# A change to a kernel

A Trainium2 kernel in Tile. Each change is traced through the code before it is run; then its result is given, and at the end why.

## The inputs

From the reference program:

~~~python
kernel_name = 'mk_xattn_ffn_d2_seqx_r8_7acc7f'
~~~

The reference program's inputs, by name, type and shape:

~~~text
x: float32 [8, 256, 128]
ctx_1024: float32 [8, 256, 128]
mask_Bx16xS2_ik1: int32 [8, 16, 256]
L0_xattn_Wq: float32 [128, 128]
L0_xattn_bq: float32 [128]
L0_xattn_Wk: float32 [128, 128]
L0_xattn_bk: float32 [128]
L0_xattn_Wv: float32 [128, 128]
L0_xattn_bv: float32 [128]
L0_ffn_W_router: float32 [128, 8]
L0_ffn_b_router: float32 [8]
L0_ffn_W1: float32 [8, 128, 512]
L0_ffn_b1: float32 [8, 512]
L0_ffn_W2: float32 [8, 512, 128]
L0_ffn_b2: float32 [8, 128]
L1_xattn_w_q: float32 [1024, 128]
L1_xattn_w_k: float32 [1024, 128]
L1_xattn_w_v: float32 [1024, 128]
L1_xattn_w_o: float32 [128, 1024]
L1_ffn_W_gate: float32 [128, 8]
L1_ffn_Wg: float32 [8, 128, 352]
L1_ffn_Wu: float32 [8, 128, 352]
L1_ffn_Wd: float32 [8, 352, 128]
~~~

## The kernel

This version passes the check below.

~~~python
import math
from contextlib import ExitStack
import concourse.bass as bass
import concourse.tile as tile
from concourse import mybir
from concourse.bass import ts
from concourse.masks import make_identity
from concourse._compat import with_exitstack
F32 = mybir.dt.float32
I32 = mybir.dt.int32
BF16 = mybir.dt.bfloat16
AF = mybir.ActivationFunctionType
ALU = mybir.AluOpType
AX = mybir.AxisListType
P = 128
B = 8
S = 256
QT = S // P
D = 128
H = 16
DK0 = 8
DK1 = 64
E = 8
FF0 = 512
FF1 = 352
G = 512
GT = G // P
NG = B * S // G
T = B * S
NT = T // P
NJ = (2 * T + E * (P - 1)) // P
ROW = D + 2
XT = T + P
NX = E * XT + E * P
NEG = -1.0e9
HUGE = 1.0e30
HH = H // 2
NS = QT * HH
LAG = 15
NC = H * DK1 // P
NU = NC // 2
NPART = 3
R_MASK = NPART * NPART * DK0
R_MAX = R_MASK + 2
R_ALL = R_MAX + NPART
VP = 32
EPS = 1e-5
CH0 = [(c * P, P) for c in range(FF0 // P)]
CH1 = [(c, min(P, FF1 - c)) for c in range(0, FF1, P)]
@with_exitstack
def kernel_body(
    ctx: ExitStack,
    tc: tile.TileContext,
    x: bass.AP,
    ctxT: bass.AP,
    hash_k: bass.AP,
    hash_q: bass.AP,
    wq0: bass.AP,
    wk0: bass.AP,
    bq0: bass.AP,
    bk0: bass.AP,
    wv0: bass.AP,
    bv0: bass.AP,
    wr0: bass.AP,
    br0: bass.AP,
    w1: bass.AP,
    b1: bass.AP,
    w2: bass.AP,
    b2: bass.AP,
    wq1: bass.AP,
    wk1: bass.AP,
    wv1: bass.AP,
    wo1: bass.AP,
    wr1: bass.AP,
    wg: bass.AP,
    wu: bass.AP,
    wd: bass.AP,
    out: bass.AP,
):
    nc = tc.nc
    cst = ctx.enter_context(tc.tile_pool(name="cst", bufs=1))
    kv = ctx.enter_context(tc.tile_pool(name="kv", bufs=2))
    wk = ctx.enter_context(tc.tile_pool(name="wk", bufs=2))
    sm = ctx.enter_context(tc.tile_pool(name="sm", bufs=2))
    dp = ctx.enter_context(tc.tile_pool(name="dp", bufs=3, space=bass.MemoryType.DRAM))
    dr = ctx.enter_context(tc.tile_pool(name="dr", bufs=1, space=bass.MemoryType.DRAM))
    ps = ctx.enter_context(tc.tile_pool(name="ps", bufs=2, space=bass.MemoryType.PSUM))
    ET = mybir.EngineType
    ctx.enter_context(tc.manual_schedule(engines={ET.PE, ET.Activation, ET.DVE, ET.SP}))
    def bank(tag, name, dt=F32):
        return ps.tile([P, 512 * 4 // mybir.dt.size(dt)], dt, tag=tag, name=name, bufs=1 if tag in ("pv", "y") else 2)
    writes = {}
    def after(dma, key):
        for w in writes.get(key, ()):
            tc.add_manual_dep(
                dma.ins, w.ins.name,
                mybir.DependencyInfo(mybir.DependencyClass.Sync, mybir.DependencyReason.DATA),
                reason="rows by index",
            )
        return dma
    def free(key, dma):
        tc.declare_no_dep(dma.ins, group=key, reason="disjoint rows")
        tc.add_to_no_dep_group(key, dma.ins)
        writes.setdefault(key, []).append(dma)
    side = []
    def tick():
        for g in list(side):
            if next(g, side) is side:
                side.remove(g)
    def drain():
        while side:
            tick()
    def load(shape, src, name, dt=F32, pool=cst, tag=None, bufs=None, eng=nc.sync):
        t = pool.tile(shape, dt, tag=tag or name, name=name, bufs=bufs)
        eng.dma_start(out=t, in_=src)
        return t
    xb = [cst.tile([P, QT, D], F32, tag=f"x{b}", name=f"x{b}") for b in range(B)]
    xt = [xb[i // QT][:, i % QT, :] for i in range(NT)]
    ct = [cst.tile([P, S], F32, tag=f"c{b}", name=f"c{b}") for b in range(B)]
    def load_x(b):
        nc.sync.dma_start(out=xb[b], in_=x[ts(b, S), :].rearrange("(t p) d -> p t d", p=P))
    def load_c(b):
        nc.sync.dma_start(out=ct[b], in_=ctxT[:, ts(b, S)])
    brow = wk.tile([1, 2, D], F32, tag="xnT4", name="brow", bufs=1)
    with nc.allow_non_contiguous_dma(reason="two rows of biases, once"):
        for i, src in enumerate((bq0, bk0)):
            nc.scalar.dma_start(
                out=brow[:, i, :].rearrange("o (d g j) -> o d g j", d=DK0, g=4),
                in_=src.rearrange("(o j z) g -> o z g j", o=1, z=32)[:, :DK0],
            )
    load_x(0)
    wq0_pad = load([P, 4, P], wq0, "wq0p", pool=wk, tag="g2", bufs=5)
    load_c(0)
    wk0_pad = load([P, 4, P], wk0, "wk0p", pool=wk, tag="g2", bufs=5)
    mask_sb = load([P, S], hash_k.rearrange("b (h s) -> (b h) s", s=S), "mask", dt=I32, pool=wk, tag="ns", bufs=4)
    load_x(1)
    load_c(1)
    wv0_sb = load([P, D], wv0, "wv0")
    bv0_sb = load([P, D], bv0.to_broadcast([P, D]), "bv0")
    load_x(2)
    load_c(2)
    wr0_sb = cst.tile([P, E], F32, tag="wr0", name="wr0")
    br0_sb = cst.tile([P, E], F32, tag="br0", name="br0")
    b2_sb = cst.tile([E, D], F32, tag="b2", name="b2")
    wr1_sb = cst.tile([P, E], F32, tag="wr1", name="wr1")
    w2_sb = cst.tile([P, E, len(CH0), D], F32, tag="w2", name="w2")
    wq1_sb = cst.tile([P, H * DK1], F32, tag="wq1", name="wq1")
    wk1_sb = cst.tile([P, H * DK1], F32, tag="wk1", name="wk1")
    wv1_sb = cst.tile([P, H * DK1], F32, tag="wv1", name="wv1")
    wo1_sb = cst.tile([P, NC, D], F32, tag="wo1", name="wo1")
    wa0 = dr.tile([E, D, FF0 + len(CH0)], F32, tag="wa0", name="wa0")
    wa1 = dr.tile([E, D, 2 * FF1], F32, tag="wa1", name="wa1")
    def put(out, in_):
        return lambda: nc.sync.dma_start(out=out, in_=in_)
    w1s = [put(wa0[e, :, :FF0], w1[e]) for e in range(E)]
    w2s = [put(w2_sb[:, e], w2[e].rearrange("(c p) d -> p c d", p=P)) for e in range(E)]
    w1s += [
        put(t[:, ts(c, 512)], src[:, ts(c, 512)])
        for c in range(2) for t, src in ((wk1_sb, wk1), (wv1_sb, wv1), (wq1_sb, wq1))
    ]
    w1s.append(put(wo1_sb, wo1.rearrange("(c p) d -> p c d", p=P)))
    later = [put(wr0_sb, wr0), put(br0_sb, br0.to_broadcast([P, E])), put(b2_sb, b2), put(wr1_sb, wr1)]
    for b in range(3, B):
        later += [lambda b=b: load_x(b), lambda b=b: load_c(b)] + w1s[:3] + w2s[:1]
        del w1s[:3], w2s[:1]
    later += w2s + w1s
    def load_packed():
        for e in range(E):
            for i, src in enumerate((wg, wu)):
                nc.sync.dma_start(out=wa1[e, :, i * FF1 : (i + 1) * FF1], in_=src[e])
                yield
    def load_later():
        for f in later:
            f()
            yield
            yield
        with nc.allow_non_contiguous_dma(reason="rows of four biases, once"):
            nc.sync.dma_start(out=wa0[:, :, FF0:], in_=b1.rearrange("p (e c) -> e p c", e=E))
        yield
        b2q = cst.tile([E, NPART, D], BF16, tag="b2q", name="b2q")
        b2r = wk.tile([E, D], F32, tag="xT", name="b2r", bufs=3)
        nc.vector.tensor_copy(b2q[:, 0, :], b2_sb)
        nc.vector.tensor_tensor(b2r, b2_sb, b2q[:, 0, :], ALU.subtract)
        nc.vector.tensor_copy(b2q[:, 1, :], b2r)
        nc.vector.tensor_tensor(b2q[:, 2, :], b2r, b2q[:, 1, :], ALU.subtract)
        yield
        for i in range(NPART):
            nc.sync.dma_start(out=b2p[i : i + 1, :], in_=b2q[:, i, :])
        for i in range(2):
            yield
            t = wk.tile([P, E, ROW], I32, tag="rows", name=f"blank{i}")
            nc.gpsimd.memset(t, 0)
            nc.gpsimd.iota(t[:, :, D : D + 1], pattern=[[P, E]], base=2 * T + i * E * P, channel_multiplier=1)
            yield
            yield
            for to in ((xs[0][E * XT :, :], xs[1][E * XT :, :]), (blank,))[i]:
                nc.sync.dma_start(out=to.rearrange("(k p) w -> p k w", p=P), in_=t.bitcast(F32))
    ident = cst.tile([P, P], F32, tag="ident", name="ident")
    make_identity(nc, ident)
    one = cst.tile([1, 1], F32, tag="one", name="one")
    nc.gpsimd.memset(one, 1.0)
    mhalf = cst.tile([P, GT], F32, tag="mhalf", name="mhalf")
    nc.gpsimd.memset(mhalf, -0.5)
    minus1 = cst.tile([P, GT], F32, tag="minus1", name="minus1")
    nc.gpsimd.memset(minus1, -1.0)
    ident_b = cst.tile([P, P], BF16, tag="identb", name="identb")
    nc.vector.tensor_copy(ident_b, ident)
    wq0_sb = cst.tile([P, D], F32, tag="wq0", name="wq0")
    wk0_sb = cst.tile([P, D], F32, tag="wk0", name="wk0")
    b2p = cst.tile([NPART, E * D], BF16, tag="b2p", name="b2p")
    xs = [dr.tile([NX, ROW], F32, tag=f"xs{l}", name=f"xs{l}") for l in range(2)]
    ys = [dr.tile([2 * T + 2 * E * P, D], F32, tag=f"ys{l}", name=f"ys{l}") for l in range(2)]
    blank = dr.tile([E * P, ROW], F32, tag="blank", name="blank")
    q9s, k9s, v0s = [], [], []
    for i in range(3):
        q9s.append(kv.tile([P, H, S], BF16, tag="q9", name=f"q9_{i}", bufs=3))
        k9s.append(kv.tile([P, H, S], BF16, tag="k9", name=f"k9_{i}", bufs=3))
    for i in range(4):
        v0s.append(kv.tile([P, QT, H, VP], F32, tag="v1", name=f"v0_{i}", bufs=4))
    ones = cst.tile([P, P], BF16, tag="ones", name="ones")
    upper = cst.tile([P, P], BF16, tag="upper", name="upper")
    dest = cst.tile([P, NT, 2], I32, tag="dest", name="dest")
    tile_no = cst.tile([P, 1], F32, tag="tno", name="tno")
    full = cst.tile([P, E, NT], F32, tag="full", name="full")
    upto = cst.tile([P, E, E], F32, tag="upto", name="upto")
    tri = cst.tile([P, S], F32, tag="tri", name="tri")
    rev = cst.tile([P, GT, E], F32, tag="rev", name="rev")
    taken = [cst.tile([P, NT + 1, E], F32, tag=f"tk{l}", name=f"tk{l}") for l in range(2)]
    minus = cst.tile([H, S], BF16, tag="minus", name="minus")
    nc.gpsimd.memset(minus, -1.0)
    def for_maxima(i):
        for r in range(R_MAX, R_ALL):
            nc.sync.dma_start(out=k9s[i][r : r + 1, :, :], in_=minus)
    def buffers(i):
        nc.gpsimd.memset(v0s[i], 0.0)
        nc.gpsimd.memset(v0s[i][:, :, :, DK0 : DK0 + 1], 1.0)
    def constants():
        nc.gpsimd.memset(v0s[3], 0.0)
        nc.gpsimd.memset(v0s[3][:, :, :, DK0 : DK0 + 1], 1.0)
        nc.gpsimd.memset(ones, 1.0)
        nc.gpsimd.affine_select(
            out=upper, in_=ones, pattern=[[1, P]], compare_op=ALU.is_gt, fill=0.0,
            base=0, channel_multiplier=-1,
        )
        nc.gpsimd.iota(dest, pattern=[[2 * P, NT], [P, 2]], base=0, channel_multiplier=1)
        nc.gpsimd.iota(tile_no, pattern=[[0, 1]], base=0, channel_multiplier=1, allow_small_or_imprecise_dtypes=True)
        nc.gpsimd.iota(
            full, pattern=[[XT, E], [P, NT]], base=0, channel_multiplier=0, allow_small_or_imprecise_dtypes=True
        )
        yield
        nc.gpsimd.memset(upto, 1.0)
        nc.gpsimd.affine_select(
            out=upto, in_=upto, pattern=[[1, E], [-1, E]], compare_op=ALU.is_ge, fill=0.0,
            base=0, channel_multiplier=0,
        )
        nc.gpsimd.memset(tri, 0.0)
        nc.gpsimd.affine_select(
            out=tri[:, P:], in_=tri[:, P:], pattern=[[-1, P]], compare_op=ALU.is_ge,
            fill=-HUGE, base=0, channel_multiplier=1,
        )
        for e in range(E):
            nc.gpsimd.memset(rev[:, :, e : e + 1], float(E - e))
        for l in range(2):
            nc.gpsimd.tensor_copy(taken[l][:, 0, :], full[:, :, 0])
        yield
    def norm_T(tiles, name, rows=None):
        n = len(tiles)
        mv = sm.tile([P, GT, 2], F32, tag="mv", name=f"mv{name}", bufs=3)
        for i, t in enumerate(tiles):
            st = sm.tile([P, 6], F32, tag="bn", name=f"st{name}_{i}", bufs=3)
            nc.vector.bn_stats(out=st, in_=t)
            nc.vector.bn_aggr(out=mv[:, i, :], in_=st)
            if i == 1 and n > 2:
                yield
        ve = sm.tile([P, GT], F32, tag="ve", name=f"ve{name}", bufs=3)
        nc.vector.tensor_scalar(ve[:, :n], mv[:, :n, 1], EPS, None, ALU.add)
        rs = sm.tile([P, GT], F32, tag="rs", name=f"rs{name}", bufs=3)
        nc.gpsimd.tensor_tensor(rs[:, :n], ve[:, :n], mhalf[:, :n], ALU.pow)
        yield
        yield
        xns = []
        for i, t in enumerate(tiles):
            if rows is None:
                xn = sm.tile([P, D], F32, tag="xn", name=f"xn{name}_{i}", bufs=4)
                to = xn
            else:
                xn = rows[:, i, 0, :D]
                to, t = rows[:, i, :, :D], t.unsqueeze(1).to_broadcast([P, 2, D])
            nc.vector.tensor_scalar(to, t, mv[:, i, 0:1], rs[:, i : i + 1], ALU.subtract, ALU.mult)
            xns.append(xn)
            if i == 1 and n > 2:
                yield
        yield
        pt = bank("pt", f"np{name}")
        for i, xn in enumerate(xns):
            nc.tensor.transpose(pt[:, ts(i, P)], xn, ident)
        xnT = wk.tile([P, n * P], F32, tag=f"xnT{n}", name=f"xnT{name}", bufs=2 if n == QT else 1)
        nc.scalar.copy(xnT, pt[:, : n * P])
        yield
        return xnT
    c0 = [{} for _ in range(B)]
    def prep0(b):
        q9, k9, v = q9s[b % 3], k9s[b % 3], v0s[b % 4]
        xnT = yield from norm_T(xt[b * QT : (b + 1) * QT], f"a{b}")
        pq = bank("pt", f"pq0_{b}")
        nc.tensor.matmul(pq[:, :S], lhsT=wq0_sb, rhs=xnT, start=True, stop=True)
        nc.tensor.matmul(pq[:, S:], lhsT=wk0_sb, rhs=ct[b], start=True, stop=True)
        f = wk.tile([P, 2, S], F32, tag="g2", name=f"qk{b}", bufs=5)
        nc.scalar.activation(f[:, 0, :], pq[:, :S], AF.Identity, bias=bqk[:, 0:1], scale=1.0 / math.sqrt(DK0))
        nc.scalar.activation(f[:, 1, :], pq[:, S:], AF.Identity, bias=bqk[:, 1:2])
        yield
        part = wk.tile([P, NPART, 2, S], BF16, tag="pT", name=f"part{b}")
        rest = wk.tile([P, 2, S], F32, tag="g2", name=f"rest{b}", bufs=5)
        eng = nc.vector if b < 2 else nc.gpsimd
        eng.tensor_copy(part[:, 0], f)
        eng.tensor_tensor(rest, f, part[:, 0], ALU.subtract)
        eng.tensor_copy(part[:, 1], rest)
        eng.tensor_tensor(part[:, 2], rest, part[:, 1], ALU.subtract)
        yield
        pv = bank("pt", f"pvp0_{b}")
        for t in range(QT):
            nc.tensor.matmul(pv[:, ts(t, D)], lhsT=ct[b][:, ts(t, P)], rhs=wv0_sb, start=True, stop=True)
        nc.vector.tensor_tensor(
            v[:, :, :, :DK0],
            pv[:, : QT * D].rearrange("p (t h d) -> p t h d", t=QT, d=DK0),
            bv0_sb.rearrange("p (h d) -> p h d", d=DK0).unsqueeze(1).to_broadcast([P, QT, H, DK0]),
            ALU.add,
        )
        yield
        for _ in range(6 if b >= 2 else 0):
            yield
        for t, k in ((q9, 0), (k9, 2)):
            for i in range(2):
                nc.sync.dma_start(
                    out=t[R_MASK + i : R_MASK + i + 1, :, :], in_=mrow[b * H : (b + 1) * H, k + i, :]
                )
            yield
        rows = dp.tile([2, R_MASK, H, S], BF16, tag="rows", name=f"rows{b}")
        for n, by in ((0, "(i j d) h s -> j (d h) i s"), (1, "(i j d) h s -> i (d h) j s")):
            to = rows[n].rearrange(by, i=NPART, j=NPART)
            eng = nc.scalar if b == 0 and n == 1 else nc.sync
            for i in range(NPART):
                eng.dma_start(out=to[i], in_=part[:, :, n, :])
                if b > 1 and i:
                    yield
        nc.sync.dma_start(out=q9[:R_MASK, :, :], in_=rows[0])
        nc.sync.dma_start(out=k9[:R_MASK, :, :], in_=rows[1])
        yield
    def scores(b, i):
        if i == 0:
            c0[b]["mx"] = sm.tile([P, QT, H], F32, tag="mx", name=f"mx{b}", bufs=3)
        u, qt = divmod(i, QT)
        sc = bank("sc", f"sc{b}_{i}").rearrange("p (h s) -> p h s", s=S)
        for k in range(2):
            h = 2 * u + k
            nc.tensor.matmul(
                sc[:, k, :], lhsT=q9s[b % 3][:R_MAX, h, ts(qt, P)], rhs=k9s[b % 3][:R_MAX, h, :],
                start=True, stop=True,
            )
        nc.vector.tensor_reduce(c0[b]["mx"][:, qt, 2 * u : 2 * u + 2], sc, AX.X, ALU.max)
    def maxima(b, hf):
        mx = c0[b]["mx"][:, :, ts(hf, HH)]
        m3 = sm.tile([P, QT, NPART, HH], BF16, tag="m3", name=f"m3_{b}_{hf}")
        rest = sm.tile([P, QT, HH], F32, tag="mrest", name=f"mrest{b}_{hf}")
        nc.vector.tensor_copy(m3[:, :, 0, :], mx)
        nc.vector.tensor_tensor(rest, mx, m3[:, :, 0, :], ALU.subtract)
        nc.vector.tensor_copy(m3[:, :, 1, :], rest)
        nc.vector.tensor_tensor(m3[:, :, 2, :], rest, m3[:, :, 1, :], ALU.subtract)
        yield
        pm = bank("pt", f"pm{b}_{hf}", BF16)
        for qt in range(QT):
            nc.tensor.transpose(
                pm[: NPART * HH, ts(qt, P)], m3[:, qt].rearrange("p r h -> p (r h)"), ident_b
            )
        mT = sm.tile([NPART * HH, S], BF16, tag="mT", name=f"mT{b}_{hf}")
        nc.scalar.copy(mT, pm[: NPART * HH, :S])
        yield
        for r in range(NPART):
            nc.sync.dma_start(
                out=q9s[b % 3][R_MAX + r : R_MAX + r + 1, ts(hf, HH), :], in_=mT[ts(r, HH), :]
            )
        yield
    def probs(b, h):
        st = bank("st", f"st{b}_{h}")
        for t in range(QT):
            nc.tensor.matmul(
                st[:, ts(t, S)], lhsT=k9s[b % 3][:R_ALL, h, ts(t, P)], rhs=q9s[b % 3][:R_ALL, h, :],
                start=True, stop=True,
            )
        if h % 4 == 0:
            c0[b][h // 4] = wk.tile([P, 4, QT, S], F32, tag="pr", name=f"pT0_{b}_{h}", bufs=3)
        pT = c0[b][h // 4][:, h % 4]
        nc.scalar.activation(pT.rearrange("p t s -> p (t s)"), st, AF.Exp)
    def values0(b, g):
        if g % 2 == 0:
            c0[b]["o"] = bank(("pv", "y")[g // 2], f"o0_{b}_{g}").rearrange("p (g s) -> p g s", s=S)
        for t in range(QT):
            for j in range(4):
                h = 4 * g + j
                nc.tensor.matmul(
                    c0[b]["o"][32 * j : 32 * j + VP, g % 2, :], lhsT=v0s[b % 4][:, t, h, :],
                    rhs=c0[b][g][:, j, t, :], start=(t == 0), stop=(t == QT - 1),
                )
    def finish0(b, hf):
        o = c0[b]["o"].rearrange("p g s -> p (g s)")
        oT = wk.tile([P, 2, S], F32, tag="g2", name=f"oT0_{b}_{hf}", bufs=5)
        nc.scalar.copy(oT.rearrange("p g s -> p (g s)"), o)
        yield
        pt = bank("pt", f"po0_{b}_{hf}")
        for t in range(QT):
            for i in range(2):
                nc.tensor.transpose(pt[:, ts(2 * t + i, P)], oT[:, i, ts(t, P)], ident)
        o = pt.rearrange("p (a z) -> p a z", z=VP)
        rd = sm.tile([P, H], F32, tag="rd", name=f"rd{b}_{hf}")
        nc.vector.reciprocal(rd, o[:, :, DK0])
        on = sm.tile([P, H, DK0], F32, tag="on", name=f"on{b}_{hf}")
        nc.vector.tensor_tensor(on, o[:, :, :DK0], rd.unsqueeze(2).to_broadcast([P, H, DK0]), ALU.mult)
        yield
        w = HH * DK0
        xi = xb[b][:, :, ts(hf, w)]
        nc.vector.tensor_tensor(xi, xi, on.rearrange("p (t h) d -> p t (h d)", t=QT), ALU.add)
    def route(l, t0, GT, eng=nc.vector):
        name = f"{l}_{t0}"
        wr, br = ((wr0_sb, br0_sb), (wr1_sb, None))[l]
        tiles = slice(t0, t0 + GT)
        rows = wk.tile([P, G // P, 2, ROW], F32, tag="rows", name=f"rows{name}")[:, :GT]
        nc.gpsimd.tensor_copy(rows[:, :, :, D].bitcast(I32), dest[:, tiles, :])
        xnT = yield from norm_T(xt[tiles], f"r{name}", rows)
        pl = bank("pt", f"pl{name}")
        for i in range(GT):
            nc.tensor.matmul(pl[:, ts(i, E)], lhsT=xnT[:, ts(i, P)], rhs=wr, start=True, stop=True)
        def s8(tag):
            return sm.tile([P, GT, E], F32, tag=tag + str(GT), name=f"{tag}{name}", bufs=1)
        def s1(tag):
            return sm.tile([P, GT], F32, tag=tag + str(GT), name=f"{tag}{name}", bufs=1)
        def over(t):
            return t.unsqueeze(2).to_broadcast([P, GT, E])
        lg = s8("lg")
        logits = pl[:, : GT * E].rearrange("p (t e) -> p t e", e=E)
        if br is None:
            nc.vector.tensor_copy(lg, logits)
        else:
            nc.vector.tensor_tensor(lg, logits, br.unsqueeze(1).to_broadcast([P, GT, E]), ALU.add)
        oh = sm.tile([P, 2, GT, E], F32, tag=f"oh{GT}", name=f"oh{name}", bufs=1)
        def first_max(src, k):
            m, cand, c = s1(f"m{k}"), s8(f"ca{k}"), s1(f"c{k}")
            nc.vector.tensor_reduce(m, src, AX.X, ALU.max)
            nc.vector.tensor_tensor(cand, src, over(m), ALU.is_equal)
            nc.vector.tensor_tensor(cand, cand, rev[:, :GT], ALU.mult)
            nc.vector.tensor_reduce(c, cand, AX.X, ALU.max)
            nc.vector.tensor_tensor(oh[:, k], rev[:, :GT], over(c), ALU.is_equal)
            return m
        m1 = first_max(lg, 0)
        yield
        rest = s8("rest")
        nc.vector.scalar_tensor_tensor(rest, oh[:, 0], -HUGE, lg, ALU.mult, ALU.add)
        m2 = first_max(rest, 1)
        both = sm.tile([P, GT, E], BF16, tag=f"both{GT}", name=f"both{name}")
        eng.tensor_tensor(both, oh[:, 0], oh[:, 1], ALU.add)
        d, ex = s1("d"), s1("ex")
        eng.tensor_tensor(d, m2, m1, ALU.subtract)
        nc.scalar.activation(ex, d, AF.Exp)
        yield
        pr = bank("pt", f"pr{name}")[:, : 2 * GT * E].rearrange("p (a t e) -> p a t e", a=2, e=E)
        for a, m in enumerate((upper, ones)):
            nc.tensor.matmul(
                pr[:, a].rearrange("p t e -> p (t e)"), lhsT=m, rhs=both.rearrange("p t e -> p (t e)"),
                start=True, stop=True,
            )
        if eng is nc.gpsimd:
            seen = sm.tile([P, 2, GT, E], F32, tag=f"seen{GT}", name=f"seen{name}", bufs=1)
            nc.scalar.copy(seen, pr)
            pr = seen
        for i in range(GT):
            k = t0 + i
            eng.tensor_tensor(taken[l][:, k + 1, :], taken[l][:, k, :], pr[:, 1, i, :], ALU.add)
        rank = s8("rank")
        eng.tensor_tensor(rank, pr[:, 0], taken[l][:, tiles, :], ALU.add)
        slot = sm.tile([P, 2, GT, E], F32, tag=f"slot{GT}", name=f"slot{name}", bufs=1)
        eng.tensor_tensor(slot, oh, rank.unsqueeze(1).to_broadcast([P, 2, GT, E]), ALU.mult)
        at = sm.tile([P, 2, GT], F32, tag=f"at{GT}", name=f"at{name}", bufs=1)
        if eng is nc.vector:
            eng.tensor_reduce(at, slot, AX.X, ALU.add)
        else:
            for n in (4, 2, 1):
                to = at.unsqueeze(3) if n == 1 else slot[:, :, :, :n]
                eng.tensor_tensor(to, slot[:, :, :, :n], slot[:, :, :, n : 2 * n], ALU.add)
        ati = sm.tile([P, 2, GT], I32, tag=f"ati{GT}", name=f"ati{name}", bufs=2)
        eng.tensor_copy(ati, at)
        eng.tensor_scalar(d, ex, 1.0, None, ALU.add)
        if eng is nc.vector:
            eng.reciprocal(rows[:, :, 0, D + 1], d)
        else:
            eng.tensor_tensor(rows[:, :, 0, D + 1], d, minus1[:, :GT], ALU.pow)
        eng.tensor_tensor(rows[:, :, 1, D + 1], ex, rows[:, :, 0, D + 1], ALU.mult)
        for i in range(GT):
            for k in range(2):
                to = bass.IndirectOffsetOnAxis(ap=ati[:, k, i : i + 1], axis=0)
                free(
                    f"xs{l}",
                    nc.gpsimd.indirect_dma_start(
                        out=xs[l][:, :], out_offset=to, in_=rows[:, i, k, :], in_offset=None
                    ),
                )
    def table(l):
        n = taken[l][:, NT, :]
        last = sm.tile([P, E], I32, tag="last", name=f"last{l}")
        nc.vector.tensor_copy(last, n)
        has = sm.tile([P, E, NT], F32, tag="has", name=f"has{l}", bufs=1)
        nc.vector.tensor_tensor(has, n.unsqueeze(2).to_broadcast([P, E, NT]), full, ALU.is_gt)
        nt = sm.tile([P, E], F32, tag="nt", name=f"nt{l}")
        nc.vector.tensor_reduce(nt, has, AX.X, ALU.add)
        cum = sm.tile([P, E, E], F32, tag="cum", name=f"cum{l}", bufs=1)
        nc.vector.tensor_tensor(cum, nt.unsqueeze(1).to_broadcast([P, E, E]), upto, ALU.mult)
        end = sm.tile([P, E], F32, tag="end", name=f"end{l}")
        nc.vector.tensor_reduce(end, cum, AX.X, ALU.add)
        past = sm.tile([P, 2, E], F32, tag="past", name=f"past{l}")
        nc.vector.tensor_scalar(past[:, 0, :], end, tile_no, None, ALU.is_le)
        nc.vector.tensor_tensor(past[:, 1, :], past[:, 0, :], nt, ALU.mult)
        ek = sm.tile([P, 2], F32, tag="ek", name=f"ek{l}")
        nc.vector.tensor_reduce(ek, past, AX.X, ALU.add)
        k = sm.tile([P, 2], F32, tag="k", name=f"k{l}")
        nc.vector.tensor_scalar(k[:, 0:1], ek[:, 1:2], tile_no, -float(P), ALU.subtract, ALU.mult)
        tab = sm.tile([P, 2], I32, tag="tab", name=f"tab{l}")
        nc.vector.scalar_tensor_tensor(tab[:, 1:2], ek[:, 0:1], float(XT), k[:, 0:1], ALU.mult, ALU.add)
        nc.vector.tensor_scalar(tab[:, 0:1], ek[:, 0:1], float(E - 1), None, ALU.min)
        for i in range(E):
            eng = (nc.sync, nc.scalar)[i % 2]
            row = eng.value_load(last[0:1, i : i + 1], min_val=0, max_val=NX - P)
            free(f"xs{l}", eng.dma_start(out=xs[l][bass.ds(row, P), :], in_=blank[ts(i, P), :]))
        return tab
    def experts(l, tab):
        ch = (CH0, CH1)[l]
        w2nd = second[l].rearrange("p e c d -> p (e c d)")
        regs, tiles = {}, {}
        def look_up(j):
            def get(i, eng, hi):
                return nc.values_load(
                    tab[j : j + 1, i : i + 1], engines=(eng,), min_val=0, max_val=hi,
                    skip_runtime_bounds_check_because="table() keeps it in range for any counts",
                )
            e, row, pe = get(0, ET.SP, E - 1), get(1, ET.SP, NX - P), get(0, ET.PE, E - 1)
            regs[j] = (e, row, pe)
        def fetch(j):
            e, row, _ = regs[j]
            xj = wk.tile([P, ROW], F32, tag="xj", name=f"xj{l}_{j}", bufs=10)
            after(nc.sync.dma_start(out=xj, in_=xs[l][bass.ds(row, P), :]), f"xs{l}")
            src = (wa0, wa1)[l]
            if j % 2 == 0:
                tiles["w"] = wk.tile([P, 2, 2 * FF1], F32, tag="pr", name=f"wj{l}_{j}", bufs=3)
            wj = tiles["w"][:, j % 2, : src.shape[2]]
            nc.sync.dma_start(out=wj, in_=src[bass.ds(e, 1), :, :].rearrange("o p w -> p (o w)"))
            tiles[j] = {"x": xj, "w": wj}
        def flip(j):
            pt = bank("pt", f"px{l}_{j}")[:, :P]
            nc.tensor.transpose(pt, tiles[j]["x"][:, :D], ident)
            xT = wk.tile([P, P], F32, tag="xT", name=f"xT{l}_{j}", bufs=3)
            (nc.vector.tensor_copy if l == 0 else nc.scalar.copy)(xT, pt)
            tiles[j]["xT"] = xT
        def hidden(j):
            xT, wj = tiles[j]["xT"], tiles[j]["w"]
            if l == 0:
                hs, phs = [], []
                for z in range(2):
                    hs.append(wk.tile([P, 2, P], F32, tag="g2", name=f"h{l}_{j}_{z}", bufs=5))
                    phs.append(bank(("sc", "st")[z], f"ph{l}_{j}_{z}"))
                    for i in range(2):
                        o = (2 * z + i) * P
                        nc.tensor.matmul(phs[z][:, ts(i, P)], lhsT=wj[:, o : o + P], rhs=xT, start=True, stop=True)
                for i in range(2):
                    bias = [wj[:, FF0 + c : FF0 + c + 1] for c in (i, 2 + i)]
                    nc.scalar.activation(hs[0][:, i, :], phs[0][:, ts(i, P)], AF.Relu, bias=bias[0])
                    nc.vector.tensor_scalar(hs[1][:, i, :], phs[1][:, ts(i, P)], bias[1], 0.0, ALU.add, ALU.max)
                tiles[j]["h"] = [hs[c // 2][:, c % 2, :] for c in range(len(ch))]
                return
            h = wk.tile([P, len(ch), P], F32, tag="g2", name=f"h{l}_{j}", bufs=5)
            ph = bank("sc", f"ph{l}_{j}")
            for c, (o, n) in enumerate(ch):
                nc.tensor.matmul(ph[:n, ts(c, P)], lhsT=wj[:, o : o + n], rhs=xT, start=True, stop=True)
            pu = bank("st", f"pu{l}_{j}")
            for c, (o, n) in enumerate(ch):
                nc.tensor.matmul(pu[:n, ts(c, P)], lhsT=wj[:, FF1 + o : FF1 + o + n], rhs=xT, start=True, stop=True)
            k, n = len(ch) - 1, ch[-1][1]
            s = wk.tile([P, len(ch), P], F32, tag="ns", name=f"s{l}_{j}", bufs=4)
            for part, cols in ((slice(0, P), slice(0, k)), (slice(0, n), slice(k, k + 1))):
                a = slice(cols.start * P, cols.stop * P)
                nc.scalar.activation(s[part, cols, :].rearrange("p c s -> p (c s)"), ph[part, a], AF.Silu)
                nc.vector.tensor_tensor(
                    h[part, cols, :].rearrange("p c s -> p (c s)"),
                    s[part, cols, :].rearrange("p c s -> p (c s)"), pu[part, a], ALU.mult,
                )
            tiles[j]["h"] = [h[:, c, :] for c in range(len(ch))]
        def result(j):
            t = tiles.pop(j)
            e = regs.pop(j)[2]
            y = bank(("y", "pv")[j % 2], f"y{l}_{j}")[:, :D]
            if l == 0:
                nc.tensor.matmul(y, lhsT=ones[:NPART, :], rhs=b2p[:, bass.ds(e * D, D)], start=True, stop=False)
            for c, (o, n) in enumerate(ch):
                nc.tensor.matmul(
                    y, lhsT=t["h"][c][:n, :], rhs=w2nd[:n, bass.ds(e * (len(ch) * D) + c * D, D)],
                    start=(l == 1 and c == 0), stop=(c == len(ch) - 1),
                )
            yj = wk.tile([P, D], F32, tag="yj", name=f"yj{l}_{j}", bufs=3)
            nc.vector.tensor_scalar(yj, y, t["x"][:, D + 1 : D + 2], None, ALU.mult)
            to = bass.IndirectOffsetOnAxis(ap=t["x"][:, D : D + 1].bitcast(I32), axis=0)
            free(f"ys{l}", nc.gpsimd.indirect_dma_start(out=ys[l][:, :], out_offset=to, in_=yj, in_offset=None))
        ahead = 4
        for j in range(ahead):
            look_up(j)
        for j in range(ahead):
            fetch(j)
        flip(0)
        for j in range(NJ + 1):
            if j + ahead < NJ:
                look_up(j + ahead)
            if j < NJ:
                hidden(j)
            if j + 1 < NJ:
                flip(j + 1)
            if j >= 1:
                result(j - 1)
            if j + ahead < NJ:
                fetch(j + ahead)
            tick()
    def combine(l, b):
        tag, bufs = ("pr", 3) if l == 1 or b < 2 else ("xnT4", 1)
        y = wk.tile([P, QT, 2, D], F32, tag=tag, name=f"yy{l}_{b}", bufs=bufs)
        src = ys[l][ts(b, 2 * S), :].rearrange("(a p) d -> p a d", p=P)
        after(nc.sync.dma_start(out=y.rearrange("p t k d -> p (t k) d"), in_=src), f"ys{l}")
        yield
        eng = nc.gpsimd if l == 1 and b % 3 == 2 else nc.vector
        eng.tensor_tensor(y[:, :, 0, :], y[:, :, 0, :], y[:, :, 1, :], ALU.add)
        eng.tensor_tensor(xb[b], xb[b], y[:, :, 0, :], ALU.add)
        if l == 1:
            nc.sync.dma_start(out=out[ts(b, S), :].rearrange("(t p) d -> p t d", p=P), in_=xb[b])
    c1 = [{} for _ in range(B)]
    def project(b, w, which):
        c = c1[b]
        pb = bank("pt", f"p{which}1_{b}_{w}")
        if which == "v":
            hf, t = divmod(w, 2)
            if t == 0:
                c["v", hf] = kv.tile([P, QT, 512], F32, tag="v1", name=f"v1_{b}_{hf}", bufs=4)
            nc.tensor.matmul(pb, lhsT=ct[b][:, ts(t, P)], rhs=wv1_sb[:, ts(hf, 512)], start=True, stop=True)
            nc.vector.tensor_copy(c["v", hf][:, t, :], pb)
            return
        if w == 0:
            c[which] = kv.tile([P, NC, S], F32, tag=which + "9", name=f"{which}1_{b}", bufs=3)
        for i in range(2):
            wt, src = (wk1_sb, ct[b]) if which == "k" else (wq1_sb, c["xnT"])
            nc.tensor.matmul(pb[:, ts(i, S)], lhsT=wt[:, ts(2 * w + i, P)], rhs=src, start=True, stop=True)
        to = c[which][:, 2 * w : 2 * w + 2, :].rearrange("p c s -> p (c s)")
        if which == "k":
            nc.vector.tensor_copy(to, pb)
        else:
            nc.scalar.activation(to, pb, AF.Copy, scale=1.0 / math.sqrt(DK1))
    def enter1(b):
        yield from combine(0, b)
        c1[b]["xnT"] = yield from norm_T(xt[b * QT : (b + 1) * QT], f"b{b}")
    def keys_values(b):
        for w in range(NU):
            project(b, w, "k")
            yield
            project(b, w, "v")
            yield
    units = [{} for _ in range(B * NU)]
    def scores1(k):
        b, w = divmod(k, NU)
        u = units[k]
        u["s"] = {}
        for a in range(2):
            c = 2 * w + a
            for r in range(2):
                u["s"][a, r] = bank(("sc", "st")[a], f"s1_{k}_{a}_{r}")
            for qt, n in ((1, S), (0, P)):
                for r in range(2):
                    rows = slice(DK1 * r, DK1 * (r + 1))
                    nc.tensor.matmul(
                        u["s"][a, r][:, (1 - qt) * S : (1 - qt) * S + n],
                        lhsT=c1[b]["q"][rows, c, ts(qt, P)], rhs=c1[b]["k"][rows, c, :n],
                        start=True, stop=True,
                    )
        u["sum"] = sm.tile([P, 8], F32, tag="sum", name=f"sum{k}", bufs=4)
        u["p"] = wk.tile([P, 4, S + P], F32, tag="pr", name=f"p1_{k}", bufs=3)
    def least(k, i):
        u = units[k]
        s = u["s"][divmod(i, 2)]
        ns = wk.tile([P, S + P], F32, tag="ns", name=f"ns{k}_{i}", bufs=4)
        nm = sm.tile([P, 2], F32, tag="nm", name=f"nm{k}_{i}", bufs=4)
        for a, (o, n) in enumerate(((0, S), (S, P))):
            nc.vector.tensor_tensor_reduce(
                out=ns[:, o : o + n], in0=s[:, o : o + n], in1=tri[:, S - n :], scale=-1.0, scalar=3.0e38,
                op0=ALU.add, op1=ALU.min, accum_out=nm[:, a : a + 1],
            )
        u["n", i] = (ns, nm)
    def exps(k, i):
        u = units[k]
        ns, nm = u.pop(("n", i))
        p = u["p"][:, i, :]
        for a, (o, n) in enumerate(((0, S), (S, P))):
            nc.scalar.activation(
                p[:, o : o + n], ns[:, o : o + n], AF.Exp, bias=nm[:, a : a + 1], scale=-1.0,
                accum_out=u["sum"][:, 2 * i + a : 2 * i + a + 1],
            )
    def normalise(k):
        u = units[k]
        rd = sm.tile([P, 8], F32, tag="rd1", name=f"rd1_{k}", bufs=2)
        nc.vector.reciprocal(rd, u["sum"])
        rd = rd.rearrange("p (i a) -> p i a", a=2)
        for a, (o, n) in enumerate(((0, S), (S, P))):
            p = u["p"][:, :, o : o + n]
            nc.gpsimd.tensor_tensor(p, p, rd[:, :, a : a + 1].to_broadcast([P, 4, n]), ALU.mult)
    def flip1(k, z):
        u = units[k]
        if z == 0:
            u["pT"] = wk.tile([P, 12, P], F32, tag="pT", name=f"pT1_{k}", bufs=2)
        pt = bank("pt", f"pt1_{k}_{z}")
        for n in range(4):
            i, m = divmod(4 * z + n, 3)
            nc.tensor.transpose(pt[:, ts(n, P)], u["p"][:, i, (S, 0, P)[m] :][:, :P], ident)
        to = u["pT"][:, 4 * z : 4 * z + 4, :].rearrange("p a q -> p (a q)")
        (nc.vector.tensor_copy if z == 1 else nc.scalar.copy)(to, pt)
    def values1(k):
        b, w = divmod(k, NU)
        u = units[k]
        o = bank("pv", f"o1_{k}").rearrange("p (a s) -> p a s", s=S)
        v = c1[b]["v", w // 2]
        for a in range(2):
            for t in range(QT):
                for r in range(2):
                    i = 2 * a + r
                    cols = ts(4 * (w % 2) + i, DK1)
                    pT = u["pT"][:, 3 * i + 2 * t : 3 * i + 2 + t, :].rearrange("p a q -> p (a q)")
                    nc.tensor.matmul(
                        o[DK1 * r : DK1 * (r + 1), a, t * P :], lhsT=v[:, t, cols], rhs=pT,
                        start=(t == 0), stop=True, skip_group_check=True,
                    )
        oT = wk.tile([P, 2, S], F32, tag="g2", name=f"oT1_{k}", bufs=5)
        nc.vector.tensor_copy(oT.rearrange("p a s -> p (a s)"), o.rearrange("p a s -> p (a s)"))
        c1[b].setdefault("oT", []).append(oT)
    def output(b, qt):
        y = bank("y", f"y1_{b}_{qt}")[:, :D]
        for c in range(NC):
            nc.tensor.matmul(
                y, lhsT=c1[b]["oT"][c // 2][:, c % 2, ts(qt, P)], rhs=wo1_sb[:, c, :],
                start=(c == 0), stop=(c == NC - 1),
            )
        xi = xt[b * QT + qt]
        nc.vector.tensor_tensor(xi, y, xi, ALU.add)
    def attention1():
        n = B * NU
        for k in range(n + 4):
            b, w = divmod(k, NU)
            here, flips = k < n, 0 <= k - 2 < n
            if here:
                scores1(k)
                if w == NU - 2 and b + 3 < B:
                    side.append(enter1(b + 3))
            if 0 <= k - 1 < n:
                normalise(k - 1)
            nxt = b + 1 < B and here
            for z in range(3):
                if flips:
                    flip1(k - 2, z)
                if here:
                    least(k, z)
                if nxt:
                    project(b + 1, w, "kvq"[z])
                if here:
                    exps(k, z)
            bo, wo = divmod(k - 6, NU)
            tick()
            if here:
                least(k, 3)
            if 0 <= bo < B and wo in (0, 1):
                output(bo, wo)
                if wo == 1 and (bo % 2 == 1 or bo == B - 2) and bo + 1 < B:
                    m = QT if bo == B - 2 else GT
                    side.append(route(1, QT * (bo + 1) - m, m))
            if flips:
                values1(k - 2)
            if here:
                exps(k, 3)
    for t, pad in ((wq0_sb, wq0_pad), (wk0_sb, wk0_pad)):
        nc.gpsimd.tensor_copy(
            t.rearrange("p (d h) -> p h d", h=H),
            pad.rearrange("p g (j z) -> p (g j) z", z=32)[:, :, :DK0],
        )
    bqk = cst.tile([P, 2], F32, tag="bqk", name="bqk")
    pb = bank("pt", "pb")
    for i in range(2):
        nc.tensor.matmul(pb[:, i : i + 1], lhsT=brow[:, i, :], rhs=one, start=True, stop=True)
    nc.vector.tensor_scalar(bqk[:, 0:1], pb[:, 0:1], 1.0 / math.sqrt(DK0), None, ALU.mult)
    nc.vector.tensor_copy(bqk[:, 1:2], pb[:, 1:2])
    mrow = wk.tile([P, 4, S], BF16, tag="ns", name="mrow", bufs=4)
    first = prep0(0)
    next(first)
    next(first)
    next(first)
    nc.vector.tensor_scalar(mrow[:, 0, :], mask_sb, NEG, None, ALU.mult)
    nc.vector.tensor_scalar(mrow[:, 1, :], mask_sb, -NEG, NEG, ALU.mult, ALU.add)
    nc.vector.tensor_scalar(mrow[:, 2, :], mask_sb, -1.0, 1.0, ALU.mult, ALU.add)
    nc.vector.tensor_copy(mrow[:, 3, :], mask_sb)
    side.append(first)
    tick()
    tick()
    for i in range(3):
        buffers(i)
    tick()
    side.append(prep0(1))
    drain()
    for i in range(3):
        for_maxima(i)
    side += [constants(), load_later()]
    for n in range(NS * B + LAG + 24):
        b, i = divmod(n, NS)
        if n < NS * B:
            scores(b, i)
        if 0 <= n - LAG < H * B:
            probs(*divmod(n - LAG, H))
        g, r = divmod(n - LAG - 5, 4)
        if r == 0 and 0 <= g < 4 * B:
            values0(*divmod(g, 4))
            if g % 2:
                side.append(finish0(g // 4, g % 4 // 2))
        if i in (HH, 0) and HH <= n <= NS * B:
            side.append(maxima((n - 1) // NS, 1 if i == 0 else 0))
        if i == 2 and b + 2 < B:
            side.append(prep0(b + 2))
        if i == 6 and b in (3, 5, 7):
            side.append(route(0, 2 * (b - 3), GT, nc.gpsimd))
        if n == NS * B + 6:
            side.append(route(0, NT - 2 * QT, QT))
        if n == NS * B + 8:
            side.append(keys_values(0))
        tick()
    second = {0: w2_sb}
    side.append(route(0, NT - QT, QT))
    drain()
    experts(0, table(0))
    second[1] = cst.tile([P, E, len(CH1), D], F32, tag="w2", name="wd")
    side += [enter1(0), enter1(1)]
    drain()
    for w in range(NU):
        project(0, w, "q")
    side.append(enter1(2))
    tick()
    tick()
    side.append(load_packed())
    for c, (o, m) in enumerate(CH1):
        nc.sync.dma_start(out=second[1][:m, :, c, :], in_=wd[:, o : o + m, :].rearrange("e p d -> p e d"))
    attention1()
    side.append(route(1, NT - QT, QT))
    drain()
    experts(1, table(1))
    for b in range(B):
        side.append(combine(1, b))
    drain()
def _layout(inputs):
    import numpy as np
    a = {k: np.asarray(v) for k, v in inputs.items()}
    def heads0(w):
        t = np.zeros((D, 4, 4, 32), w.dtype)
        t[..., :DK0] = w.T.reshape(D, 4, 4, DK0)
        return t.reshape(D, 4, P)
    def bias0(v):
        t = np.zeros((4, 32, 4), v.dtype)
        t[:, :DK0, :] = v.reshape(4, 4, DK0).transpose(1, 2, 0)
        return t.reshape(P, 4)
    mask = a["mask_Bx16xS2_ik1"]
    laid = {
        "x": a["x"].reshape(B * S, D),
        "ctxT": a["ctx_1024"].reshape(B * S, D).T,
        "hash_k": mask.reshape(B, H * S),
        "hash_q": mask.reshape(B, H, QT, P).transpose(3, 0, 2, 1).reshape(P, B * QT * H),
        "wq0": heads0(a["L0_xattn_Wq"]),
        "wk0": heads0(a["L0_xattn_Wk"]),
        "bq0": bias0(a["L0_xattn_bq"]),
        "bk0": bias0(a["L0_xattn_bk"]),
        "wv0": a["L0_xattn_Wv"].T,
        "bv0": a["L0_xattn_bv"].reshape(1, D),
        "wr0": a["L0_ffn_W_router"],
        "br0": a["L0_ffn_b_router"].reshape(1, E),
        "w1": a["L0_ffn_W1"],
        "b1": a["L0_ffn_b1"].reshape(E, FF0 // P, P).transpose(2, 0, 1).reshape(P, -1),
        "w2": a["L0_ffn_W2"],
        "b2": a["L0_ffn_b2"],
        "wq1": a["L1_xattn_w_q"].T,
        "wk1": a["L1_xattn_w_k"].T,
        "wv1": a["L1_xattn_w_v"].T,
        "wo1": a["L1_xattn_w_o"].T,
        "wr1": a["L1_ffn_W_gate"],
        "wg": a["L1_ffn_Wg"],
        "wu": a["L1_ffn_Wu"],
        "wd": a["L1_ffn_Wd"],
    }
    return {k: np.ascontiguousarray(v) for k, v in laid.items()}
def kernel(**inputs):
    import concourse.bacc as _bacc
    from concourse.bass_utils import run_bass_kernel_spmd as _run
    nc = _bacc.Bacc("TRN2", target_bir_lowering=False, num_devices=1)
    arrays, args = {}, []
    for name, v in _layout(inputs).items():
        arrays[f"in_{name}"] = v
        args.append(nc.dram_tensor(f"in_{name}", v.shape, mybir.dt.from_np(v.dtype), kind="ExternalInput").ap())
    args.append(nc.dram_tensor("out_0", (B * S, D), F32, kind="ExternalOutput").ap())
    with tile.TileContext(nc) as tc:
        kernel_body(tc, *args)
    r = _run(nc, [arrays], core_ids=[0])
    return r.results[0]["out_0"].reshape(B, S, D)
~~~

## The check

Each version is built for the chip and then run in the instruction-level simulator with its race detector on. The run must end, and the outputs must be finite and agree with the reference within bounds. A version can fail by a data race, a semaphore race, a deadlock, NaN or inf, wrong values, a read of memory that it has not written, or a refusal by the build. The simulator fills memory that was never written with NaN and refuses most reads of bytes that still belong to an earlier tile. Tile gives a tile its slot at its first write; tiles of one tag take their slots in the order in which the code first writes them, while other ready work may be reordered; a deadlock over slots is found when the kernel is built.

## Change 1, to the kernel above

~~~diff
--- before.py
+++ after.py
@@ -87,7 +87,11 @@
     ps = ctx.enter_context(tc.tile_pool(name="ps", bufs=2, space=bass.MemoryType.PSUM))
     ET = mybir.EngineType
     ctx.enter_context(tc.manual_schedule(engines={ET.PE, ET.Activation, ET.DVE, ET.SP}))
+    third = ["pt", "pt", "y"]
     def bank(tag, name, dt=F32):
+        if tag == "any":
+            third.append(third.pop(0))
+            tag = third[-1]
         return ps.tile([P, 512 * 4 // mybir.dt.size(dt)], dt, tag=tag, name=name, bufs=1 if tag in ("pv", "y") else 2)
     writes = {}
     def after(dma, key):
@@ -107,6 +111,15 @@
         for g in list(side):
             if next(g, side) is side:
                 side.remove(g)
+    turn = []
+    def one_by_one(g):
+        def run():
+            while turn:
+                yield from turn[0]
+                turn.pop(0)
+        turn.append(g)
+        if len(turn) == 1:
+            side.append(run())
     def drain():
         while side:
             tick()
@@ -207,7 +220,8 @@
     nc.vector.tensor_copy(ident_b, ident)
     wq0_sb = cst.tile([P, D], F32, tag="wq0", name="wq0")
     wk0_sb = cst.tile([P, D], F32, tag="wk0", name="wk0")
-    b2p = cst.tile([NPART, E * D], BF16, tag="b2p", name="b2p")
+    b2p = cst.tile([P, E * D], BF16, tag="b2p", name="b2p")
+    nc.gpsimd.memset(b2p, 0.0)
     xs = [dr.tile([NX, ROW], F32, tag=f"xs{l}", name=f"xs{l}") for l in range(2)]
     ys = [dr.tile([2 * T + 2 * E * P, D], F32, tag=f"ys{l}", name=f"ys{l}") for l in range(2)]
     blank = dr.tile([E * P, ROW], F32, tag="blank", name="blank")
@@ -232,8 +246,10 @@
         for r in range(R_MAX, R_ALL):
             nc.sync.dma_start(out=k9s[i][r : r + 1, :, :], in_=minus)
     def buffers(i):
-        nc.gpsimd.memset(v0s[i], 0.0)
-        nc.gpsimd.memset(v0s[i][:, :, :, DK0 : DK0 + 1], 1.0)
+        nc.vector.memset(v0s[i], 0.0)
+        nc.vector.memset(v0s[i][:, :, :, DK0 : DK0 + 1], 1.0)
+    for i in range(3):
+        buffers(i)
     def constants():
         nc.gpsimd.memset(v0s[3], 0.0)
         nc.gpsimd.memset(v0s[3][:, :, :, DK0 : DK0 + 1], 1.0)
@@ -335,12 +351,21 @@
                     out=t[R_MASK + i : R_MASK + i + 1, :, :], in_=mrow[b * H : (b + 1) * H, k + i, :]
                 )
             yield
+        if b == 0:
+            queues = [nc.sync, nc.scalar, nc.sync, nc.scalar, nc.gpsimd]
+            for i in range(NPART):
+                for j in range(NPART):
+                    r = (i * NPART + j) * DK0
+                    for n, t in ((0, q9), (1, k9)):
+                        queues.append(queues.pop(0))
+                        queues[-1].dma_start(out=t[r : r + DK0, :, :], in_=part[:, (i, j)[n], n, :])
+            yield
+            return
         rows = dp.tile([2, R_MASK, H, S], BF16, tag="rows", name=f"rows{b}")
         for n, by in ((0, "(i j d) h s -> j (d h) i s"), (1, "(i j d) h s -> i (d h) j s")):
             to = rows[n].rearrange(by, i=NPART, j=NPART)
-            eng = nc.scalar if b == 0 and n == 1 else nc.sync
             for i in range(NPART):
-                eng.dma_start(out=to[i], in_=part[:, :, n, :])
+                nc.sync.dma_start(out=to[i], in_=part[:, :, n, :])
                 if b > 1 and i:
                     yield
         nc.sync.dma_start(out=q9[:R_MASK, :, :], in_=rows[0])
@@ -456,9 +481,9 @@
         nc.vector.scalar_tensor_tensor(rest, oh[:, 0], -HUGE, lg, ALU.mult, ALU.add)
         m2 = first_max(rest, 1)
         both = sm.tile([P, GT, E], BF16, tag=f"both{GT}", name=f"both{name}")
-        eng.tensor_tensor(both, oh[:, 0], oh[:, 1], ALU.add)
+        nc.vector.tensor_tensor(both, oh[:, 0], oh[:, 1], ALU.add)
         d, ex = s1("d"), s1("ex")
-        eng.tensor_tensor(d, m2, m1, ALU.subtract)
+        nc.vector.tensor_tensor(d, m2, m1, ALU.subtract)
         nc.scalar.activation(ex, d, AF.Exp)
         yield
         pr = bank("pt", f"pr{name}")[:, : 2 * GT * E].rearrange("p (a t e) -> p a t e", a=2, e=E)
@@ -495,6 +520,8 @@
         eng.tensor_tensor(rows[:, :, 1, D + 1], ex, rows[:, :, 0, D + 1], ALU.mult)
         for i in range(GT):
             for k in range(2):
+                if eng is nc.gpsimd:
+                    yield
                 to = bass.IndirectOffsetOnAxis(ap=ati[:, k, i : i + 1], axis=0)
                 free(
                     f"xs{l}",
@@ -595,7 +622,7 @@
             e = regs.pop(j)[2]
             y = bank(("y", "pv")[j % 2], f"y{l}_{j}")[:, :D]
             if l == 0:
-                nc.tensor.matmul(y, lhsT=ones[:NPART, :], rhs=b2p[:, bass.ds(e * D, D)], start=True, stop=False)
+                nc.tensor.matmul(y, lhsT=ones, rhs=b2p[:, bass.ds(e * D, D)], start=True, stop=False)
             for c, (o, n) in enumerate(ch):
                 nc.tensor.matmul(
                     y, lhsT=t["h"][c][:n, :], rhs=w2nd[:n, bass.ds(e * (len(ch) * D) + c * D, D)],
@@ -637,7 +664,7 @@
     c1 = [{} for _ in range(B)]
     def project(b, w, which):
         c = c1[b]
-        pb = bank("pt", f"p{which}1_{b}_{w}")
+        pb = bank("any" if b else "pt", f"p{which}1_{b}_{w}")
         if which == "v":
             hf, t = divmod(w, 2)
             if t == 0:
@@ -710,12 +737,13 @@
         rd = rd.rearrange("p (i a) -> p i a", a=2)
         for a, (o, n) in enumerate(((0, S), (S, P))):
             p = u["p"][:, :, o : o + n]
-            nc.gpsimd.tensor_tensor(p, p, rd[:, :, a : a + 1].to_broadcast([P, 4, n]), ALU.mult)
+            eng = nc.vector if k == B * NU - 1 and a == 1 else nc.gpsimd
+            eng.tensor_tensor(p, p, rd[:, :, a : a + 1].to_broadcast([P, 4, n]), ALU.mult)
     def flip1(k, z):
         u = units[k]
         if z == 0:
             u["pT"] = wk.tile([P, 12, P], F32, tag="pT", name=f"pT1_{k}", bufs=2)
-        pt = bank("pt", f"pt1_{k}_{z}")
+        pt = bank("any", f"pt1_{k}_{z}")
         for n in range(4):
             i, m = divmod(4 * z + n, 3)
             nc.tensor.transpose(pt[:, ts(n, P)], u["p"][:, i, (S, 0, P)[m] :][:, :P], ident)
@@ -740,7 +768,7 @@
         nc.vector.tensor_copy(oT.rearrange("p a s -> p (a s)"), o.rearrange("p a s -> p (a s)"))
         c1[b].setdefault("oT", []).append(oT)
     def output(b, qt):
-        y = bank("y", f"y1_{b}_{qt}")[:, :D]
+        y = bank("pv", f"y1_{b}_{qt}")[:, :D]
         for c in range(NC):
             nc.tensor.matmul(
                 y, lhsT=c1[b]["oT"][c // 2][:, c % 2, ts(qt, P)], rhs=wo1_sb[:, c, :],
@@ -759,6 +787,11 @@
                     side.append(enter1(b + 3))
             if 0 <= k - 1 < n:
                 normalise(k - 1)
+            bo, wo = divmod(k - 6, NU)
+            if 0 <= bo < B and wo in (0, 1):
+                output(bo, wo)
+                if wo == 1 and bo + 1 < B:
+                    one_by_one(route(1, QT * bo, QT))
             nxt = b + 1 < B and here
             for z in range(3):
                 if flips:
@@ -769,19 +802,14 @@
                     project(b + 1, w, "kvq"[z])
                 if here:
                     exps(k, z)
-            bo, wo = divmod(k - 6, NU)
             tick()
             if here:
                 least(k, 3)
-            if 0 <= bo < B and wo in (0, 1):
-                output(bo, wo)
-                if wo == 1 and (bo % 2 == 1 or bo == B - 2) and bo + 1 < B:
-                    m = QT if bo == B - 2 else GT
-                    side.append(route(1, QT * (bo + 1) - m, m))
             if flips:
                 values1(k - 2)
             if here:
                 exps(k, 3)
+            tick()
     for t, pad in ((wq0_sb, wq0_pad), (wk0_sb, wk0_pad)):
         nc.gpsimd.tensor_copy(
             t.rearrange("p (d h) -> p h d", h=H),
@@ -805,8 +833,6 @@
     side.append(first)
     tick()
     tick()
-    for i in range(3):
-        buffers(i)
     tick()
     side.append(prep0(1))
     drain()
@@ -829,14 +855,14 @@
         if i == 2 and b + 2 < B:
             side.append(prep0(b + 2))
         if i == 6 and b in (3, 5, 7):
-            side.append(route(0, 2 * (b - 3), GT, nc.gpsimd))
+            one_by_one(route(0, 2 * (b - 3), GT, nc.gpsimd))
         if n == NS * B + 6:
-            side.append(route(0, NT - 2 * QT, QT))
+            one_by_one(route(0, NT - 2 * QT, QT))
         if n == NS * B + 8:
             side.append(keys_values(0))
         tick()
     second = {0: w2_sb}
-    side.append(route(0, NT - QT, QT))
+    one_by_one(route(0, NT - QT, QT))
     drain()
     experts(0, table(0))
     second[1] = cst.tile([P, E, len(CH1), D], F32, tag="w2", name="wd")
@@ -851,7 +877,7 @@
     for c, (o, m) in enumerate(CH1):
         nc.sync.dma_start(out=second[1][:m, :, c, :], in_=wd[:, o : o + m, :].rearrange("e p d -> p e d"))
     attention1()
-    side.append(route(1, NT - QT, QT))
+    one_by_one(route(1, NT - QT, QT))
     drain()
     experts(1, table(1))
     for b in range(B):
~~~

### Trace

1. The hunks in order.
 - `third` and `bank("any")`: tags rotate pt, pt, y.
 - `one_by_one`: runs `route` generators in sequence.
 - `b2p`: 3 rows become 128, with a Pool memset.
 - `buffers`: moves to DVE and is called earlier.
 - `prep0(0)`: 18 direct SBUF DMAs on three queues.
 - `route`: `both` and `d` on DVE, and a yield before each scatter in the Pool form.
 - The b2 matmul: K goes from 3 to 128.
 - `project` (b>0) and `flip1`: "any" banks.
 - `normalise`: the last half of the last unit on DVE.
 - `output`: bank "pv".
 - `attention1`: output earlier, one two-tile route per batch, and two `tick()` calls per k.
 - Layer 0 and the last route: through `one_by_one`.

2. "any" banks. `third.append(third.pop(0))` gives pt, pt, y, repeating. `bufs` is computed after the tag is replaced, so pt has 2 and y has 1. The total is sc 2, st 2, pt 2, pv 1, y 1, which is 8 banks. Each `project` and `flip1` emits its evacuating copy immediately after its PE work, as do `values1` and `output` on pv. This rotation alone adds no wait on a later line.

3. `one_by_one`. Can a route be lost or started twice? `len(turn) == 1` adds a runner only when the list was empty, and `run` pops after each generator ends. Layer 0 queues t0 = 0, 4, 8 (four tiles each), then 12 and 14 (two each), so `taken` advances in order. The Pool route has 6 norm yields, 2 more, then 8 for scatters, 16 in all, and routes start 32 ticks apart. This closes.

4. `b2p`. The memset zeroes 128 rows and the DMAs `b2p[i : i + 1, :]` then fill 0 to 2. With `ones` as [128,128], rows 3 to 127 add zero. The bytes per partition are unchanged. Both are bf16 SBUF operands. Sound.

5. `buffers`. `nc.vector.memset(v0s[i], 0.0)` and the ones column now precede all of `prep0(0)`, whose write to `v[:, :, :, :DK0]` comes later still. The first-write order of tag v1 remains 0, 1, 2, then 3 in `constants`. Closed.

6. `prep0(0)` DMAs. The destination `t[r : r + DK0, :, :]` is [8,16,256] and the source `part[:, (i, j)[n], n, :]` is [128,256], 32768 elements each. The partitions of `part` run as (d h), from `t.rearrange("p (d h) -> p h d", h=H)`, so row-major order matches d, h, s. For (i,j) = (0,0), (1,1), (2,2) r is 0, 32, 64; the last row is 71, below R_MASK = 72. The old path put part i in q and part j in k, and so does `(i, j)[n]`. The destination's later dims stay inside a partition, which meets the Trainium skill's DMA rule that partitions come from dim 0 only. No dtype cast occurs.

7. `route` and `normalise` details. `both` and `d` are SBUF tiles written by DVE; Tile orders the later readers. The yield before a scatter leaves `rows` and `ati` alive longer, but no second route starts meanwhile. The first Pool route runs from n = 54 to about 70; the `blank` tiles of tag rows come near n = 79. In `normalise`, DVE multiplies SBUF tiles, which is legal.

8. Tick arithmetic in `attention1`. The new routes have two tiles, so `norm_T` takes `tag=f"xnT{n}"` = "xnT2", with `bufs=2 if n == QT`. Previously most routes there had four tiles and used "xnT4". The other user of "xnT2" is `enter1`, whose tile stays alive as `c1[b]["xnT"]` until the last `project(b, 3, "q")`. Do two slots suffice now?

 `enter1` needs five `next` calls to reach `nc.scalar.copy(xnT, ...)`: the combine load; adds and statistics; an empty yield; the scaling; then transposes and copy. A two-tile `route` needs four: rows and statistics; an empty yield; the scaling; the copy. Its `pl` matmuls come with the fifth.

9. First trips, NU = 4, two ticks per k. `enter1(2)` had two calls before the loop; at k = 0 it takes calls 3 and 4, and at k = 1 it copies. xnT(0) is finished and xnT(1) is read until k = 3: two live. `enter1(3)` is added at k = 2 and copies in the first tick of k = 4, after xnT(1) ended. Two live again, no route yet.

10. Middle trip. `enter1(4)` is added at k = 6 (b = 1, w = 2): calls 1, 2 at k = 6; 3, 4 at k = 7; call 5, the copy, in the first tick of k = 8. xnT(2) ended with `project(2, 3, "q")` at k = 7, so it gets that slot.

 `output(0, 1)` falls where k - 6 = 1, so k = 7, and there `one_by_one(route(1, QT * bo, QT))` is added before the ticks. Route calls 1, 2 are at k = 7, call 3 is in the first tick of k = 8, and call 4, its xnT copy, in the second tick of k = 8.

 At that copy xnT(3) is still read by `project(3, w, "q")` at k = 9, 10, 11, and xnT(4) by `project(4, ...)` from k = 12. Both slots are held by tiles whose last readers are written later, so the route's ACT copy is a third live "xnT2" tile.

11. Can the wait be met? ACT, PE and DVE are in `tc.manual_schedule(...)`, so ACT keeps code order and stops at this copy. Could PE still reach `project(3, 3, "q")` at k = 11? At k = 9 the first tick emits the `pl` matmuls, which read the route's xnT, and PE, also in code order, stops there. Even before that, `flip1(7, 0)` and `flip1(7, 2)` have `nc.scalar.copy` evacuations behind the blocked ACT copy, as does `project(3, 1, "q")`'s `nc.scalar.activation`. The last readers of xnT(3) are beyond this point. The cycle is: ACT copy waits for the release of xnT(3), that for PE at k = 11, that for the `pl` matmuls at k = 9, that for the ACT copy.

12. Does the pairing recur or depend on timing? For β = 2 to 5, xnT(β+2) arrives in the first tick of k = 4β and route β - 2 copies in the second, with xnT(β+1) live to k = 4β + 3. It is fixed by the emitted order. Swapping the two copies would still leave three live tiles. The original single tick put the `enter1` copy at w = 2 and kept routes of four tiles on "xnT4", so this overlap is new.

13. Last trips. For bo = 6 the route has no later `enter1`, and the final route runs in `drain()`; these fit two slots.

14. Weighing. The DMA rewrite, K = 128 bias, bank rotation and route queue close. The "xnT2" shortage at k = 8 is certain under code-order queues, and Tile resolves slots at build, so a slot deadlock is expected before any value is computed. The only doubt is whether manual scheduling binds ACT and PE strictly to code order.

Verdict before the run: it deadlocks (chance of passing: 6 in 100).

### Result

The version deadlocked.

~~~text
DeadlockException: Deadlock detected!
Tile rows1_4_6253 (needed by I-6254, InstTensorCopy from kernel.py::452) is waiting for a slot of tag 'rows' of pool 'wk' (bufs=2); all of that tag's slots are held by rows1_0_5336, rows1_2_5795.
Tile yy0_6_6145 (needed by I-6146, InstDMACopy from kernel.py::657) is waiting for a slot of tag 'xnT4' of pool 'wk' (bufs=1); all of that tag's slots are held by yy0_5_5687.
Tile xnTr1_0_5467 (needed by I-5468, InstTensorCopy from kernel.py::314) is waiting for a slot of tag 'xnT2' of pool 'wk' (bufs=2); all of that tag's slots are held by xnTb3_5043, xnTb4_5443.
Tile pk1_3_1_5498 (needed by I-5499, InstMatmult from kernel.py::679) is waiting for a slot of tag 'pt' of pool 'ps' (bufs=2); all of that tag's slots are held by npr1_0_5464, pt1_7_0_5488.
If the tiles on a line above must be live at the same time, raise bufs= for their tag or give some of them another tag.
  line 934, in kernel: with tile.TileContext(nc) as tc:
~~~

## Trying a fix

Steps 8, 10 and 11 found this fault. The message's xnTr1_0_5467 is the route's copy, and the 'xnT2' holders xnTb3_5043 and xnTb4_5443 are the two tiles from enter1. The 'pt' line, with pk1_3_1_5498, is PE in the same cycle.

~~~diff
--- before.py
+++ after.py
@@ -311,5 +311,6 @@
         for i, xn in enumerate(xns):
             nc.tensor.transpose(pt[:, ts(i, P)], xn, ident)
-        xnT = wk.tile([P, n * P], F32, tag=f"xnT{n}", name=f"xnT{name}", bufs=2 if n == QT else 1)
+        tag, bufs = ("xnT2", 2) if rows is None else ("xnT4", 1)
+        xnT = wk.tile([P, n * P], F32, tag=tag, name=f"xnT{name}", bufs=bufs)
         nc.scalar.copy(xnT, pt[:, : n * P])
         yield
~~~

Only prep0 and enter1 tiles remain on xnT2, at most two live. Routes share xnT4 with yy0: yy0_4 is read at k = 6, the first layer 1 route copies at k = 8 and is read at k = 9, and yy0_5 loads at k = 10. This repeats every four trips. The slot already holds 2 KiB, so no space is added. Remaining risk: a later fault hidden by the deadlock. Chance of passing: 87 in 100.

The patched version passed the check.

The pass confirms that moving the route copies off "xnT2" is enough for the check; the patched version was not run on a chip. The patch cures the fault. It gives up overlap between a two-tile route of layer 1 and a layer 0 combine load on the single "xnT4" slot. Another place is `bufs=2 if n == QT`: three slots would cover the live tiles for 1 KiB more per partition, untested here. No hunk was run alone.

## Why change 1 failed

A tag needs as many slots as it has tiles live together, unless a holder's last reader can run while the next writer waits. Code order on the manually scheduled engines rules that out here. That a slot is held until the last reader is inferred from the message and the code. Before the change, the same `enter1(b + 3)` line was safe: routes running beside a later `enter1` had four tiles and used "xnT4".

On a chip. The build stops while the instructions are being ordered, so no program exists and nothing reaches a chip.

The trace in hindsight. The verdict before the run was right, for the right cause. Steps 8 to 10 decided it. Step 11 places PE's stop at the `pl` matmuls, "PE, also in code order, stops there". The message shows PE stopped earlier, at pk1_3_1, because both "pt" slots are held. Of the two flips in its remark after "Even before that", PE reaches only flip1(7, 0): flip1(7, 2) is written after pk1_3_1. So the reported cycle closes through "pt", ahead of the one through `pl`, which code order would also close. The result settles step 14's doubt for this case: the manually scheduled engines did keep code order. No second fault appeared, and the patched version shows that the other hunks together pass the check.

To carry over. When a change alters how often side generators are advanced, or moves a tile to another tag, list by hand the first write and last read of every tile on that tag, and compare the live count with `bufs` at each trip.
